# A change to a kernel

A Trainium2 kernel in Tile. Each change is traced through the code before it is run; then its result is given, and at the end why.

## The kernel

This version passes the check below. Parts that the changes do not touch are left out, as marked.

~~~python
import math
from contextlib import ExitStack
from functools import partial
import concourse.bass as bass
import concourse.tile as tile
from concourse import mybir
from concourse.masks import make_identity
from concourse._compat import with_exitstack
F32 = mybir.dt.float32
BF16 = mybir.dt.bfloat16
I32 = mybir.dt.int32
AF = mybir.ActivationFunctionType
ALU = mybir.AluOpType
AX = mybir.AxisListType
PSUM = bass.MemoryType.PSUM
DRAM = bass.MemoryType.DRAM
P = 128
H = 4
D = 32
BAND = 16
EPS = 1e-5
NEG = -1e38
NT = 4
GA = 8
GB = 16
RUN = 32
SAFE = 30.0
LARGE = 1e20
EXP_SET = "natural_log_exp_and_others"
class Consts:
    pass
def load_constants(ctx, tc, x, t_wiT, t_woT, f_wiT, f_woT, w1T, w2T, cols, rows):
    nc = tc.nc
    B, T, FB, C = x.shape
    k = Consts()
    k.NI = w1T.shape[1] // P
    const = ctx.enter_context(tc.tile_pool(name="const", bufs=1))
    k.const = const
    k.cols = const.tile([P, 16], F32, name="cols_sb")
    nc.sync.dma_start(k.cols, cols)
    k.rows = const.tile([P, 3, C], F32, name="rows_sb")
    for i in range(3):
        nc.sync.dma_start(k.rows[:, i, :], rows[i : i + 1, :].partition_broadcast(P).squeeze(1))
    def weight(src, n, name):
        t = const.tile([P, n], F32, name=name)
        nc.scalar.dma_start(t, src)
        return t
# ... lines 48 to 50 left out
    k.w2T = const.tile([P, k.NI, C], F32, name="w2T_sb")
    nc.scalar.dma_start(k.w2T, w2T.rearrange("(j p) c -> p j c", p=P))
    k.ident = const.tile([P, P], F32, name="ident")
    make_identity(nc, k.ident)
    k.mhalf = const.tile([P, NT], F32, name="mhalf")
    nc.vector.memset(k.mhalf, -0.5)
    dram = ctx.enter_context(tc.tile_pool(name="dram", bufs=1, space=DRAM))
    k.x1 = [dram.tile([T, FB, C], F32, name=f"x1_{b}") for b in range(B)]
    return k
def shifted_path(tc, k, x, out):
    nc = tc.nc
    B, T, FB, C = x.shape
    NI = k.NI
    NC_T = T // P
    scale = 1.0 / math.sqrt(D)
    with ExitStack() as ctx:
        gconst = ctx.enter_context(tc.tile_pool(name="gconst", bufs=1))
        xpool = ctx.enter_context(tc.tile_pool(name="gx", bufs=3))
        work = ctx.enter_context(tc.tile_pool(name="gwork", bufs=3))
        small = ctx.enter_context(tc.tile_pool(name="gsmall", bufs=6))
        ps_s = ctx.enter_context(tc.tile_pool(name="gps_s", bufs=2, space=PSUM))
        ps = ctx.enter_context(tc.tile_pool(name="gps", bufs=4, space=PSUM))
        ident_b = gconst.tile([P, P], BF16, name="ident_b")
        nc.vector.tensor_copy(ident_b, k.ident)
        mask_t = gconst.tile([P, 3, P], BF16, name="mask_t")
# ... lines 76 to 81 left out
        mask_f = gconst.tile([P, NT, P], BF16, name="mask_f")
# ... lines 83 to 89 left out
        for i in (2, 7):
            t = gconst.tile([P, 1], F32, name=f"bqs{i}")
            nc.vector.tensor_scalar_mul(t, k.cols[:, i : i + 1], scale)
            bqs.append(t)
        def col(i):
            return k.cols[:, i : i + 1]
        def norm_transposed(src, w_col, b_col):
            stats = small.tile([P, NT, 6], F32, name="stats")
            mv = small.tile([P, NT, 2], F32, name="mv")
# ... lines 99 to 101 left out
            rstd = small.tile([P, NT], F32, name="rstd")
            nc.gpsimd.tensor_scalar(rstd, mv[:, :, 1], EPS, None, ALU.add)
            nc.gpsimd.tensor_tensor(rstd, rstd, k.mhalf, ALU.pow)
            xh = work.tile([P, NT, C], F32, name="xh")
            xp = ps.tile([P, NT * P], F32, name="xp", tag="ps")
# ... lines 107 to 111 left out
            xnT = work.tile([P, NT * P], F32, name="xnT")
            nc.scalar.activation(xnT, xp, AF.Identity, bias=col(b_col), scale=col(w_col))
            return xnT
        def attention(src, dst, which, banks, mask, exp_after):
# ... lines 116 to 118 left out
            qp = ps.tile([P, NT * P], F32, name="qp", tag="ps")
            nc.tensor.matmul(qp, wi[:, 0:C], xnT, start=True, stop=True)
            qT = work.tile([P, NT * P], F32, name="qT")
            nc.scalar.activation(qT, qp, AF.Identity, bias=bqs[which], scale=scale)
            kp = ps.tile([P, NT * P], F32, name="kp", tag="ps")
            nc.tensor.matmul(kp, wi[:, C : 2 * C], xnT, start=True, stop=True)
            kT = work.tile([P, NT * P], F32, name="kT")
            nc.scalar.activation(kT, kp, AF.Identity, bias=col(c0 + 3), scale=1.0)
            vp = ps.tile([P, NT, C], F32, name="vp", tag="ps")
# ... lines 128 to 131 left out
            v = work.tile([P, NT, C], F32, name="v")
            nc.vector.tensor_copy(v, vp)
            pT = {}
            for bi, (rows_, _) in enumerate(banks):
                nb = sum(len(ks) for _, _, ks in rows_)
                nr = len(rows_)
                for hp in range(H // 2):
                    sp = ps_s.tile([P, 2, 512], F32, name="sp")
# ... lines 140 to 153 left out
                    nmax = small.tile([P, 2, nr], F32, name="nmax")
# ... lines 155 to 165 left out
                    p = work.tile([P, 2, nb * P], F32, name="p", tag="p")
                    rsum = small.tile([P, 2, nr], F32, name="rsum")
# ... lines 168 to 192 left out
                    for j in range(2):
                        tp = ps.tile([P, 512], F32, name="tp", tag="ps")
# ... lines 195 to 198 left out
                        t = work.tile([P, nb * P], F32, name="pT", tag="pT", bufs=6)
# ... lines 200 to 204 left out
            op = ps.tile([P, NT * P], F32, name="op", tag="ps")
# ... lines 206 to 215 left out
            oT = work.tile([P, NT * P], F32, name="oT")
            nc.scalar.activation(oT, op, AF.Identity, bias=col(c0 + 4), scale=1.0)
            yp = ps.tile([P, NT, C], F32, name="yp", tag="ps")
# ... lines 219 to 223 left out
        def order_act(ins, after):
            if after is not None:
                tc.add_manual_dep(
                    ins.ins, after.name,
                    mybir.DependencyInfo(mybir.DependencyClass.NoSync, mybir.DependencyReason.DATA),
                    reason="activation tables",
                )
# ... lines 231 to 235 left out
        for b in range(B):
            xv = x[b].rearrange("(o p) f c -> p o f c", p=P)
            x1v = k.x1[b].rearrange("(o p) f c -> p o f c", p=P)
            for f0 in range(0, FB, GA):
                xt = xpool.tile([P, GA, NC_T, C], F32, name="xt", tag="x")
                for o in range(NC_T):
                    nc.sync.dma_start(xt[:, :, o, :], xv[:, o, f0 : f0 + GA, :])
                for g in range(0, GA, seq_per):
                    cur = xt[:, g : g + seq_per].rearrange("p f o c -> p (f o) c")
                    rd = work.tile([P, NT, C], F32, name="rd")
# ... lines 246 to 255 left out
        for b in range(B):
            x1v = k.x1[b].rearrange("t f c -> f t c")
            outv = out[b].rearrange("t f c -> f t c")
            for t0 in range(0, T, GB):
                xt = xpool.tile([P, GB, C], F32, name="xb", tag="x")
                nc.sync.dma_start(xt, x1v[:, t0 : t0 + GB, :])
                x2 = xpool.tile([P, GB, C], F32, name="x2", tag="x2", bufs=2)
# ... lines 263 to 271 left out
                for g in range(0, GB, NT):
                    cur = x2[:, g : g + NT, :]
                    xnT = norm_transposed(lambda i: cur[:, i, :], 10, 11)
                    hT = work.tile([P, NI, NT * P], F32, name="hT", bufs=2)
                    for j in range(NI):
                        hp_ = ps.tile([P, NT * P], F32, name="hp", tag="ps")
# ... lines 278 to 281 left out
                    res = work.tile([P, NT, C], F32, name="res")
# ... lines 283 to 285 left out
                    zp = ps.tile([P, NT, C], F32, name="zp", tag="ps")
# ... lines 287 to 294 left out
def fold(tc, k):
    nc = tc.nc
    const = k.const
    C = P
    scale = 1.0 / math.sqrt(D)
    def col(i):
        return k.cols[:, i : i + 1]
    k.ones = const.tile([P, P], F32, name="ones")
    nc.vector.memset(k.ones, 1.0)
    k.wf, k.wn, k.bq, k.orow = [], [], [], []
    tests = const.tile([P, 6], F32, name="tests")
    with tc.tile_pool(name="foldp", bufs=2) as fp, tc.tile_pool(name="foldps", bufs=1, space=PSUM) as pp:
        for a in range(2):
            c0 = 5 * a
            wi, wo = k.wiT[a], k.woT[a]
            bp = pp.tile([P, 2], F32, name="bp")
            nc.tensor.matmul(bp[:, 0:1], wi[:, 0:C], col(c0 + 1), start=True, stop=True)
            nc.tensor.matmul(bp[:, 1:2], wi[:, 2 * C : 3 * C], col(c0 + 1), start=True, stop=True)
            bq = const.tile([P, 1], F32, name=f"bq{a}")
            nc.vector.tensor_scalar(bq, bp[:, 0:1], col(c0 + 2), scale, ALU.add, ALU.mult)
            bv = fp.tile([P, 1], F32, name="bv")
            nc.vector.tensor_tensor(bv, bp[:, 1:2], col(c0 + 4), ALU.add)
            wf = const.tile([P, 3 * C], F32, name=f"wf{a}")
            nc.vector.tensor_scalar(wf[:, 0:C], wi[:, 0:C], col(c0), scale, ALU.mult, ALU.mult)
            nc.vector.tensor_scalar(wf[:, C : 3 * C], wi[:, C : 3 * C], col(c0), None, ALU.mult)
            wn = const.tile([P, C], F32, name=f"wn{a}")
            nc.vector.tensor_scalar(wn, wo, -1.0, None, ALU.mult)
            bvb = fp.tile([P, P], F32, name="bvb")
            nc.vector.tensor_scalar(bvb, k.ones, bv, None, ALU.mult)
            op = pp.tile([P, C], F32, name="op")
            nc.tensor.matmul(op, bvb, wo, start=True, stop=True)
            orow = const.tile([P, C], F32, name=f"orow{a}")
            nc.vector.tensor_tensor(orow, op, k.rows[:, a, :], ALU.add)
            brp = pp.tile([1, P], F32, name="brp")
            nc.tensor.matmul(brp, bq, k.ident, start=True, stop=True)
            br = fp.tile([1, P], F32, name="br")
            nc.vector.tensor_copy(br, brp)
            gq = pp.tile([P, P], F32, name="gq")
            nc.tensor.matmul(gq, wf[:, 0:C], wf[:, 0:C], start=True, stop=False)
            nc.tensor.matmul(gq, br, br, start=False, stop=True)
            gk = pp.tile([P, P], F32, name="gk")
            nc.tensor.matmul(gk, wf[:, C : 2 * C], wf[:, C : 2 * C], start=True, stop=True)
            gs = fp.tile([P, P], F32, name="gs")
# ... lines 338 to 342 left out
            for j, w in ((1, wf[:, 2 * C : 3 * C]), (2, wo)):
                sq = fp.tile([P, P], F32, name="sq")
# ... lines 345 to 350 left out
        b1p = pp.tile([P, k.NI], F32, name="b1p")
# ... lines 352 to 355 left out
        k.b1 = const.tile([P, k.NI], F32, name="b1")
        nc.vector.tensor_tensor(k.b1, b1p, k.cols[:, 12 : 12 + k.NI], ALU.add)
        k.w1f = const.tile([P, k.NI * P], F32, name="w1f")
        nc.vector.tensor_scalar(k.w1f, k.w1T, col(10), None, ALU.mult)
        tp = pp.tile([P, 6], F32, name="tp")
        nc.tensor.matmul(tp, k.ones, tests, start=True, stop=True)
        ok = fp.tile([P, 6], F32, name="ok")
        for a in range(2):
            nc.vector.tensor_scalar(
                ok[:, 3 * a : 3 * a + 1], tp[:, 3 * a : 3 * a + 1], SAFE * SAFE / (C * (C + 1)), None, ALU.is_le
            )
            nc.vector.tensor_scalar(
                ok[:, 3 * a + 1 : 3 * a + 3], tp[:, 3 * a + 1 : 3 * a + 3], LARGE, None, ALU.is_le
            )
        allok = fp.tile([P, 1], F32, name="allok")
        nc.vector.tensor_reduce(allok, ok, AX.X, ALU.min)
        flag = const.tile([P, 1], I32, name="flag")
        nc.vector.tensor_copy(flag, allok)
    return nc.values_load(flag[0:1, 0:1], min_val=0, max_val=1)
def by_rows(t):
    return t.rearrange("p (t i q) -> p i t q", i=NT, q=D)
def by_tile(t):
    return t.rearrange("p (i t q) -> p i t q", i=NT, q=D)
class Group:
    def __init__(self, path, src, dst, before=None, store=None):
        self.path, self.src, self.dst = path, src, dst
        self.before, self.store = before, store
    def load(self):
        if self.before is not None:
            self.before()
    def bias(self):
        pass
    def statistics(self):
        path, vector = self.path, self.path.vector
        self.mv = path.small.tile([P, NT, 2], F32, name="mv", bufs=16)
        stats = path.small.tile([P, NT, 6], F32, name="stats")
        for i in range(NT):
            vector.bn_stats(stats[:, i, :], self.src()[:, i, :])
        for i in range(NT):
            vector.bn_aggr(self.mv[:, i, :], stats[:, i, :])
    def root(self):
        path, gpsimd = self.path, self.path.gpsimd
        self.rstd = path.small.tile([P, NT], F32, name="rstd", bufs=16)
        gpsimd.tensor_scalar(self.rstd, self.mv[:, :, 1], EPS, None, ALU.add)
        gpsimd.tensor_tensor(self.rstd, self.rstd, path.k.mhalf, ALU.pow)
    def normalize(self):
        path, vector = self.path, self.path.vector
        self.xh = path.work.tile([P, NT, P], F32, name="xh", bufs=2)
        for i in range(NT):
            vector.tensor_scalar(
                self.xh[:, i, :], self.src()[:, i, :], self.mv[:, i, 0:1], self.rstd[:, i : i + 1],
                ALU.subtract, ALU.mult,
            )
    def turn(self):
        path = self.path
        z = path.work.tile([P, H, P], F32, name="z", bufs=2)
        path.vector.transpose(
            z.rearrange("p c (t q) -> p c t q", q=D), self.xh.rearrange("p t (c q) -> p c t q", q=D)
        )
        self.turned = path.dram.tile([H, D, NT, P], F32, name="turned")
        for i in range(NT):
            path.nc.sync.dma_start(self.turned[:, :, i, :].rearrange("c a x -> a c x"), z[rows_of(i)])
    def fetch(self):
        path = self.path
        self.xnT = path.work.tile([P, NT * P], F32, name="xnT")
        path.nc.sync.dma_start(self.xnT, self.turned.rearrange("c a i x -> (c a) (i x)"))
    def first_half(self):
        pass
    def first_function(self):
        pass
    def first_mask(self):
        pass
    def second_half(self):
        pass
    def second_function(self):
        pass
    def second_mask(self):
        pass
    def last_sum(self):
        pass
    def queries_keys(self):
        pass
    def take_query(self):
        pass
    def take_key(self):
        pass
    def values(self):
        pass
    def take_values(self):
        pass
    def weigh(self):
        pass
    def invert(self):
        pass
    def divide(self):
        pass
    def output(self):
        pass
    def finish(self):
        pass
class Attention(Group):
    which = None
    def bias(self):
        self.path.gpsimd.tensor_tensor(
            self.dst(), self.src(), self.path.k.orow[self.which].unsqueeze(1).to_broadcast([P, NT, P]), ALU.add
        )
    def queries_keys(self):
        path = self.path
        wf = path.k.wf[self.which]
        self.qp = path.bank([P, NT * P], "qp")
        product(path, self.qp, wf[:, 0:P], self.xnT)
        self.kp = path.bank([P, NT * P], "kp")
        product(path, self.kp, wf[:, P : 2 * P], self.xnT)
    def take_query(self):
        path = self.path
        self.qT = path.work.tile([P, NT * P], F32, name="qT")
        path.scalar.activation(self.qT, self.qp, AF.Identity, bias=path.k.bq[self.which], scale=1.0)
    def take_key(self):
        path = self.path
        self.kT = path.work.tile([P, NT * P], F32, name="kT")
        path.scalar.copy(self.kT, self.kp)
    def values(self):
        path = self.path
        wv = path.k.wf[self.which][:, 2 * P : 3 * P]
        self.vp = path.bank([P, NT, P], "vp")
        for i in range(NT):
            product(path, self.vp[:, i], self.xnT[:, i * P : (i + 1) * P], wv)
    def take_values(self):
        path = self.path
        self.v = path.work.tile([P, NT, P], F32, name="v")
        path.scalar.copy(self.v, self.vp)
    def invert(self):
        path = self.path
        ln = path.work.tile([P, NT * P], F32, name="ln", bufs=2)
        path.scalar.activation(ln, self.rp, AF.Ln)
        self.r0 = path.work.tile([P, NT * P], F32, name="r0", bufs=2)
        path.scalar.activation(self.r0, ln, AF.Exp, scale=-1.0)
    def invert_exactly(self):
        self.r0 = None
        self.r = self.path.work.tile([P, NT * P], F32, name="ln", bufs=2)
        self.path.vector.reciprocal(self.r, self.rp)
    def divide(self):
        path, vector = self.path, self.path.vector
        if self.r0 is None:
            self.oT = path.work.tile([P, NT * P], F32, name="oT", bufs=2)
            u = path.work.tile([P, NT * P], F32, name="u", bufs=2)
            vector.tensor_tensor(by_rows(u), by_tile(self.op), by_tile(self.r), ALU.mult)
            vector.tensor_scalar(self.oT, u, -1.0, None, ALU.mult)
            return
        t = path.work.tile([P, NT * P], F32, name="t", bufs=2)
        vector.tensor_tensor(by_rows(t), by_tile(self.rp), by_tile(self.r0), ALU.mult)
        u = path.work.tile([P, NT * P], F32, name="u", bufs=2)
        vector.tensor_tensor(by_rows(u), by_tile(self.op), by_tile(self.r0), ALU.mult)
        self.oT = path.work.tile([P, NT * P], F32, name="oT", bufs=2)
        vector.scalar_tensor_tensor(self.oT, t, 2.0, u, ALU.subtract, ALU.mult)
    def output(self):
        path = self.path
        self.yp = path.bank([P, NT, P], "yp")
        for i in range(NT):
            product(path, self.yp[:, i], self.oT[:, i * P : (i + 1) * P], path.k.wn[self.which])
    def finish(self):
        self.path.vector.tensor_tensor(self.dst(), self.yp, self.dst(), ALU.add)
        if self.store is not None:
            self.store()
def rows_of(h):
    return slice(h * D, (h + 1) * D)
def product(path, out, weights, x):
    if not path.by_columns:
        path.tensor.matmul(out, weights, x, start=True, stop=True)
        return
    for c in range(P // D):
        path.tensor.matmul(out[rows_of(c)], weights[:, rows_of(c)], x, start=True, stop=True)
class OverTime(Attention):
    which = 0
    W = 3 * P
    def scores(self, s):
        path = self.path
        W, a = self.W, 2 * s * P
        self.sp = [path.bank([P, W], "sp") for h in range(H)]
        for h in range(H):
            r = rows_of(h)
            path.tensor.matmul(
                self.sp[h][:, 0 : 2 * P], self.kT[r, a : a + P], self.qT[r, a : a + 2 * P], start=True, stop=True
            )
        for h in range(H):
            r = rows_of(h)
            path.tensor.matmul(
                self.sp[h][:, 2 * P : W], self.kT[r, a + P : a + 2 * P], self.qT[r, a + P : a + 2 * P],
                start=True, stop=True,
            )
    def weights(self, s):
        path = self.path
        for h in range(H):
            path.scalar.activation(self.p[:, s, h, 0 : self.W], self.sp[h], AF.Exp)
    def mask(self, s):
        path = self.path
        for n in (2, 0):
            blk = self.block(s, n)
            path.gpsimd.affine_select(
                out=blk, in_=blk, compare_op=ALU.is_ge, fill=path.zero, base=0,
                pattern=[[0, H], [1, P]], channel_multiplier=-1,
            )
    def block(self, s, n):
        return self.p[:, s, :, n * P : (n + 1) * P]
    def add(self, engine, s):
        engine.tensor_tensor(self.block(s, 3), self.block(s, 1), self.block(s, 2), ALU.add)
    def first_half(self):
        self.p = self.path.work.tile([P, 2, H, self.W + P], F32, name="pt", tag="p", bufs=2)
        self.scores(0)
    def first_function(self):
        self.weights(0)
    def first_mask(self):
        self.mask(0)
        self.add(self.path.gpsimd, 0)
    def second_half(self):
        self.scores(1)
    def second_function(self):
        self.weights(1)
    def second_mask(self):
        self.mask(1)
    def last_sum(self):
        self.add(self.path.vector, 1)
    def weigh_one(self, op, s):
        path, p, v, W = self.path, self.p, self.v, self.W
        for h in range(H):
            r = rows_of(h)
            path.tensor.matmul(op[r, s, :], v[:, 2 * s, r], p[:, s, h, 0 : 2 * P], start=True, stop=False)
        for h in range(H):
            r = rows_of(h)
            path.tensor.matmul(
                op[r, s, P : 2 * P], v[:, 2 * s + 1, r], p[:, s, h, 2 * P : W], start=False, stop=True
            )
    def weigh(self):
        path = self.path
        op = path.bank([P, 2, 2 * P], "op")
        rp = path.bank([P, 2, 2 * P], "rp")
        self.weigh_one(op, 0)
        sums = self.p.rearrange("p s h (n q) -> p s h n q", q=P)[:, :, :, 0:4:3, :]
        for h in range(H):
            path.tensor.matmul(rp[rows_of(h), :, :], path.k.ones[:, 0:D], sums[:, :, h], start=True, stop=True)
        self.weigh_one(op, 1)
        self.op = op.rearrange("p s q -> p (s q)")
        self.rp = rp.rearrange("p s q -> p (s q)")
class OverBands(Attention):
    which = 1
    by_vector = 1
    def scores(self, heads):
        path = self.path
        self.sp = {h: path.bank([P, NT * P], "sp") for h in heads}
        for i in range(NT):
            c = slice(i * P, (i + 1) * P)
            for h in heads:
                r = rows_of(h)
                path.tensor.matmul(self.sp[h][:, c], self.kT[r, c], self.qT[r, c], start=True, stop=True)
    def first_function(self):
        for h in range(H):
            self.path.scalar.activation(self.p[:, h].rearrange("p i q -> p (i q)"), self.sp[h], AF.Exp)
    def first_mask(self):
        path = self.path
        for h in range(H - self.by_vector):
            blk = self.p[:, h]
            for s in (1, -1):
                path.gpsimd.affine_select(
                    out=blk, in_=blk, compare_op=ALU.is_ge, fill=path.zero, base=BAND,
                    pattern=[[0, NT], [-s, P]], channel_multiplier=s,
                )
    def second_mask(self):
        path = self.path
        for h in range(H - self.by_vector, H):
            blk = self.p[:, h]
            path.vector.tensor_tensor(blk, blk, path.band.unsqueeze(1).to_broadcast([P, NT, P]), ALU.mult)
    def first_half(self):
        self.p = self.path.work.tile([P, H, NT, P], F32, name="pf", tag="p", bufs=2)
        self.scores(range(H))
    def weigh(self):
        path = self.path
        self.rp = path.bank([P, NT * P], "rp")
        for h in range(H):
            path.tensor.matmul(
                self.rp[rows_of(h), :], path.k.ones[:, 0:D], self.p[:, h].rearrange("p i q -> p (i q)"),
                start=True, stop=True,
            )
        self.op = path.bank([P, NT * P], "op")
        for i in range(NT):
            c = slice(i * P, (i + 1) * P)
            for h in range(H):
                r = rows_of(h)
                path.tensor.matmul(self.op[r, c], self.v[:, i, r], self.p[:, h, i, :], start=True, stop=True)
class FeedForward(Group):
    def bias(self):
        path = self.path
        path.gpsimd.tensor_tensor(
            self.dst(), self.src(), path.k.rows[:, 2:3, :].to_broadcast([P, NT, P]), ALU.add
        )
    def hidden(self, js):
        path = self.path
        for j in js:
            self.hp[j] = path.bank([P, NT * P], "hp")
            path.tensor.matmul(self.hp[j], path.k.w1f[:, j * P : (j + 1) * P], self.xnT, start=True, stop=True)
    def gelus(self, js):
        path = self.path
        for j in js:
            path.scalar.activation(
                by_rows(self.hT[:, j, :]), by_tile(self.hp[j]), AF.Gelu,
                bias=path.k.b1[:, j : j + 1], scale=1.0,
            )
    def first_half(self):
        self.hp = {}
        self.hT = self.path.work.tile([P, self.path.k.NI, NT * P], F32, name="hT")
        self.hidden((0, 1))
    def first_function(self):
        self.gelus((0, 1))
    def second_half(self):
        self.hidden((2, 3))
    def second_function(self):
        self.gelus((2, 3))
    def weigh(self):
        path, NI = self.path, self.path.k.NI
        self.zp = path.bank([P, NT, P], "zp")
        for i in range(NT):
            for j in range(NI):
                path.tensor.matmul(
                    self.zp[:, i], self.hT[:, j, i * P : (i + 1) * P], path.k.w2T[:, j, :],
                    start=(j == 0), stop=(j == NI - 1),
                )
    def divide(self):
        self.path.vector.tensor_tensor(self.dst(), self.zp, self.dst(), ALU.add)
        self.store()
class InOrder:
    def __init__(self, tc, engine):
        self.tc, self.engine = tc, engine
    def __getattr__(self, name):
        emit = getattr(self.engine, name)
        def pinned(*args, **kwargs):
            return self.tc.keep_in_program_order(emit(*args, **kwargs))
        return pinned
class BoundedPath:
    def __init__(self, ctx, tc, k):
        self.tc, self.nc, self.k = tc, tc.nc, k
        self.xpool = ctx.enter_context(tc.tile_pool(name="xpool", bufs=3))
        self.work = ctx.enter_context(tc.tile_pool(name="work", bufs=3))
        self.small = ctx.enter_context(tc.tile_pool(name="small", bufs=6))
        self.ps = ctx.enter_context(tc.tile_pool(name="ps", bufs=8, space=PSUM))
        self.tensor, self.vector = InOrder(tc, tc.nc.tensor), InOrder(tc, tc.nc.vector)
        self.scalar, self.gpsimd = InOrder(tc, tc.nc.scalar), InOrder(tc, tc.nc.gpsimd)
        self.dram = ctx.enter_context(tc.tile_pool(name="turns", bufs=3, space=DRAM))
        self.zero = 0.0
        once = ctx.enter_context(tc.tile_pool(name="once", bufs=1))
        self.band = once.tile([P, P], F32, name="band")
        tc.nc.gpsimd.memset(self.band, 1.0)
        for s in (1, -1):
            tc.nc.gpsimd.affine_select(
                out=self.band, in_=self.band, compare_op=ALU.is_ge, fill=0.0, base=BAND,
                pattern=[[-s, P]], channel_multiplier=s,
            )
    def bank(self, shape, name):
        return self.ps.tile(shape, F32, name=name, tag="ps")
    @staticmethod
    def of_times(ap, i, f):
        o = ap.shape[0] // P
        return ap.rearrange("(o t q) f c -> o q t f c", o=o, q=D)[i % o][:, :, f]
    @staticmethod
    def of_bands(ap, a, n):
        return ap[a : a + n].rearrange("t (m q) c -> q (t m) c", q=D)
    def quad(self, held, name, bufs):
        held[name] = self.xpool.tile([P, NT, NT, P], F32, name=name, tag=name, bufs=bufs)
    def groups(self, x, out):
        nc, k = self.nc, self.k
        B, T, FB, C = x.shape
        NC_T = T // P
        for b in range(B):
            for f0 in range(0, FB, GA):
                held = {}
                def load(g, f0=f0, b=b, held=held):
                    if g == 0:
                        self.quad(held, "x", 4)
                    for i in range(2 * g, min(2 * g + 2, NT)):
                        f = f0 + i // NC_T * NT
                        nc.sync.dma_start(held["x"][rows_of(i)], self.of_times(x[b], i, slice(f, f + NT)))
                def store(g, f0=f0, b=b, held=held):
                    for i in range(NT if g % 2 else 0):
                        f = f0 + i // NC_T * NT + g
                        nc.sync.dma_start(
                            self.of_times(k.x1[b], i, slice(f - 1, f + 1)), held["res"][rows_of(i), :, g - 1 : g + 1]
                        )
                def part(name, g, held=held):
                    if name == "res" and name not in held:
                        self.quad(held, "res", 2)
                    return held[name][:, :, g]
                for g in range(NT):
                    yield OverTime(self, partial(part, "x", g), partial(part, "res", g), partial(load, g), partial(store, g))
        for b in range(B):
            for r0 in range(0, T, RUN):
                run = []
                for t0 in range(r0, r0 + RUN, GB):
                    held = {}
                    def load(g, t0=t0, b=b, held=held):
                        if g == 0:
                            self.quad(held, "x", 4)
                            self.quad(held, "x2", 2 * RUN // GB)
                        for i in range(2 * g, min(2 * g + 2, NT)):
                            nc.sync.dma_start(
                                held["x"][rows_of(i)].rearrange("q g t c -> q (g t) c"),
                                self.of_bands(k.x1[b], t0 + NT * i, NT),
                            )
                    def store(g, t0=t0, b=b, held=held):
                        for i in range(NT if g % 2 else 0):
                            nc.sync.dma_start(
                                self.of_bands(out[b], t0 + NT * i + g - 1, 2),
                                held["res"][rows_of(i), g - 1 : g + 1].rearrange("q g t c -> q (g t) c"),
                            )
                    def part(name, g, held=held):
                        if name == "res" and name not in held:
                            self.quad(held, "res", 2)
                        return held[name][:, g]
                    run += [(g, part, load, store) for g in range(NT)]
                for g, part, load, _ in run:
                    yield OverBands(self, partial(part, "x", g), partial(part, "x2", g), partial(load, g))
                for g, part, _, store in run:
                    yield FeedForward(self, partial(part, "x2", g), partial(part, "res", g), None, partial(store, g))
    def run(self, x, out):
        groups = list(self.groups(x, out))
        def do(n, *names):
            if 0 <= n < len(groups):
                for name in names:
                    getattr(groups[n], name)()
        def at(n, kind):
            return 0 <= n < len(groups) and isinstance(groups[n], kind)
        def do_at(n, kind, *names):
            if at(n, kind):
                do(n, *names)
        A = RUN // NT
        self.scalar.preload_act_table_set(EXP_SET)
        for n in range(-11, len(groups) + 2):
            feeds = [at(n - 2 + i, FeedForward) for i in range(5)]
            bands = [at(n - 2 + i, OverBands) for i in range(5)]
            turn = feeds[2] and bands[1]
            self.by_columns = at(n - 1, Attention)
            do(n + 11, "load")
            do_at(n + 4, OverTime, "statistics")
            if bands[2] and feeds[1]:
                self.scalar.preload_act_table_set(EXP_SET)
            do_at(n + 4, FeedForward, "root")
            do(n, "first_half", "first_function", "first_mask")
            if turn:
                do(n, "second_half", "second_function")
            do_at(n + 2, Attention, "fetch")
            do_at(n + 1, FeedForward, "fetch")
            do_at(n + 2, FeedForward, "normalize", "turn")
            do_at(n + 3, Attention, "normalize", "turn")
            do_at(n + 4, OverTime, "root")
            if bands[2]:
                do(n, "second_mask")
            do(n - 1, "weigh")
            do(n - 1, "invert_exactly" if turn else "invert")
            if bands[2] or turn:
                do(n - 2, "output", "finish")
            do(n - 1, "divide")
            do_at(n + 5, FeedForward, "statistics")
            if not turn:
                do(n, "second_half", "second_function")
            if not bands[2]:
                do(n, "second_mask", "bias")
                do_at(n + A, OverBands, "bias")
                if at(n - 1, FeedForward) and at(n - 2, OverBands):
                    do_at(n + A - 1, OverBands, "statistics", "root")
                if not turn:
                    do_at(n + A, OverBands, "statistics", "root")
            do(n + 1, "queries_keys", "take_query", "take_key")
            if not bands[2] and not turn:
                do(n - 2, "output", "finish")
            do(n + 1, "values", "take_values")
            do(n, "last_sum")
def bounded_path(tc, k, x, out):
    with ExitStack() as ctx:
        BoundedPath(ctx, tc, k).run(x, out)
@with_exitstack
def conv_seq_kernel(
    ctx: ExitStack,
    tc: tile.TileContext,
    x: bass.AP,
# ... lines 837 to 845 left out
):
    k = load_constants(ctx, tc, x, t_wiT, t_woT, f_wiT, f_woT, w1T, w2T, cols, rows)
    bounded = fold(tc, k)
    with tc.If(bounded > 0) as cmp:
# ... lines 850 to 852 left out
def kernel(**inputs):
# ... lines 854 to 857 left out
    C = a["x"].shape[-1]
    columns = []
    for k in ("t", "f"):
        columns += [a[f"ln_{k}_w"], a[f"ln_{k}_b"], *a[f"{k}_bi"].reshape(3, C)]
    columns += [a["ln_n_w"], a["ln_n_b"], *a["b1"].reshape(-1, C)]
    arrays = {
        "x": a["x"],
# ... lines 865 to 873 left out
    arrays = {f"in_{k}": np.ascontiguousarray(v) for k, v in arrays.items()}
    nc = bacc.Bacc("TRN2", target_bir_lowering=False, num_devices=1)
    args = [
        nc.dram_tensor(k, v.shape, mybir.dt.from_np(v.dtype), kind="ExternalInput").ap()
        for k, v in arrays.items()
    ]
    args.append(nc.dram_tensor("out", a["x"].shape, F32, kind="ExternalOutput").ap())
    with tile.TileContext(nc, schedule_with_timeline_sim=True) as tc:
        conv_seq_kernel(tc, *args)
    r = run_bass_kernel_spmd(nc, [arrays], core_ids=[0])
    return r.results[0]["out"]
~~~

## The check

Each version is built for the chip and then run in the instruction-level simulator with its race detector on. The run must end, and the outputs must be finite and agree with the reference within bounds. A version can fail by a data race, a semaphore race, a deadlock, NaN or inf, wrong values, a read of memory that it has not written, or a refusal by the build. The simulator fills memory that was never written with NaN and refuses most reads of bytes that still belong to an earlier tile. Tile gives a tile its slot at its first write; tiles of one tag take their slots in the order in which the code first writes them, while other ready work may be reordered; a deadlock over slots is found when the kernel is built. The race detector takes semaphore waits and drains, with what follows from them, as order. Queue order serves between TensorE's matmuls and transposes, except in the row-tile case below; on another engine it does not order a compute instruction's write after an earlier compute instruction's read, whatever the distance. It also counts as data races, when nothing orders them, two engines on one PSUM bank and 32-partition quadrant, reads included; two matmuls from different row tiles of one tiling mode into one bank and quadrant; and two Pool instructions in which different Q7 cores both read or both write the same 16 partitions, the cores being counted from each operand's start partition. A wait on an engine's compute instruction covers its earlier compute instructions. Most reads of SBUF or PSUM bytes last written under another tensor's name are refused, padding included.

## Change 1, to the kernel above

~~~diff
--- before.py
+++ after.py
@@ -431,8 +431,6 @@
         pass
     def second_mask(self):
         pass
-    def last_sum(self):
-        pass
     def queries_keys(self):
         pass
     def take_query(self):
@@ -455,6 +453,7 @@
         pass
 class Attention(Group):
     which = None
+    place = {}
     def bias(self):
         self.path.gpsimd.tensor_tensor(
             self.dst(), self.src(), self.path.k.orow[self.which].unsqueeze(1).to_broadcast([P, NT, P]), ALU.add
@@ -462,9 +461,9 @@
     def queries_keys(self):
         path = self.path
         wf = path.k.wf[self.which]
-        self.qp = path.bank([P, NT * P], "qp")
+        self.qp = path.bank([P, NT * P], "qp", self.place.get("qp"))
         product(path, self.qp, wf[:, 0:P], self.xnT)
-        self.kp = path.bank([P, NT * P], "kp")
+        self.kp = path.bank([P, NT * P], "kp", self.place.get("kp"))
         product(path, self.kp, wf[:, P : 2 * P], self.xnT)
     def take_query(self):
         path = self.path
@@ -477,12 +476,12 @@
     def values(self):
         path = self.path
         wv = path.k.wf[self.which][:, 2 * P : 3 * P]
-        self.vp = path.bank([P, NT, P], "vp")
+        self.vp = path.bank([P, NT, P], "vp", self.place.get("vp"))
         for i in range(NT):
             product(path, self.vp[:, i], self.xnT[:, i * P : (i + 1) * P], wv)
     def take_values(self):
         path = self.path
-        self.v = path.work.tile([P, NT, P], F32, name="v")
+        self.v = path.work.tile([P, NT, P], F32, name="v", bufs=4)
         path.scalar.copy(self.v, self.vp)
     def invert(self):
         path = self.path
@@ -510,7 +509,7 @@
         vector.scalar_tensor_tensor(self.oT, t, 2.0, u, ALU.subtract, ALU.mult)
     def output(self):
         path = self.path
-        self.yp = path.bank([P, NT, P], "yp")
+        self.yp = path.bank([P, NT, P], "yp", self.place.get("yp"))
         for i in range(NT):
             product(path, self.yp[:, i], self.oT[:, i * P : (i + 1) * P], path.k.wn[self.which])
     def finish(self):
@@ -527,75 +526,87 @@
         path.tensor.matmul(out[rows_of(c)], weights[:, rows_of(c)], x, start=True, stop=True)
 class OverTime(Attention):
     which = 0
-    W = 3 * P
-    def scores(self, s):
-        path = self.path
-        W, a = self.W, 2 * s * P
-        self.sp = [path.bank([P, W], "sp") for h in range(H)]
-        for h in range(H):
-            r = rows_of(h)
-            path.tensor.matmul(
-                self.sp[h][:, 0 : 2 * P], self.kT[r, a : a + P], self.qT[r, a : a + 2 * P], start=True, stop=True
-            )
-        for h in range(H):
-            r = rows_of(h)
-            path.tensor.matmul(
-                self.sp[h][:, 2 * P : W], self.kT[r, a + P : a + 2 * P], self.qT[r, a + P : a + 2 * P],
-                start=True, stop=True,
-            )
-    def weights(self, s):
-        path = self.path
-        for h in range(H):
-            path.scalar.activation(self.p[:, s, h, 0 : self.W], self.sp[h], AF.Exp)
-    def mask(self, s):
-        path = self.path
-        for n in (2, 0):
-            blk = self.block(s, n)
-            path.gpsimd.affine_select(
-                out=blk, in_=blk, compare_op=ALU.is_ge, fill=path.zero, base=0,
-                pattern=[[0, H], [1, P]], channel_multiplier=-1,
-            )
-    def block(self, s, n):
-        return self.p[:, s, :, n * P : (n + 1) * P]
+    early, late = (1, 2), (0, 3)
+    def root(self):
+        path, vector = self.path, self.path.vector
+        var = self.mv[:, :, 1]
+        ln = path.small.tile([P, NT], F32, name="lnv")
+        path.scalar.activation(ln, var, AF.Ln, bias=path.eps)
+        y = path.small.tile([P, NT], F32, name="y")
+        path.scalar.activation(y, ln, AF.Exp, scale=-0.5)
+        t = path.small.tile([P, NT], F32, name="vy")
+        vector.scalar_tensor_tensor(t, var, EPS, y, ALU.add, ALU.mult)
+        vector.scalar_tensor_tensor(t, t, -0.5, y, ALU.mult, ALU.mult)
+        self.rstd = path.small.tile([P, NT], F32, name="rstd", bufs=16)
+        vector.scalar_tensor_tensor(self.rstd, t, 1.5, y, ALU.add, ALU.mult)
+    def first_tiles(self):
+        path = self.path
+        self.p0 = path.work.tile([P, 2, H, 2 * P], F32, name="p0", tag="p", bufs=3)
+        self.s0 = {h: path.bank([P, 2, 2 * P], "sp", path.banks[f"a{h}"]) for h in range(H)}
+    def second_tiles(self):
+        path = self.path
+        self.p1 = path.work.tile([P, 2, H, 2, P], F32, name="p1", tag="h", bufs=2)
+        self.s1 = {h: path.bank([P, 2, P], "sp", path.banks[f"b{h}"]) for h in range(H)}
+    def first_scores(self, h, s):
+        r, a = rows_of(h), 2 * s * P
+        self.path.tensor.matmul(
+            self.s0[h][:, s], self.kT[r, a : a + P], self.qT[r, a : a + 2 * P], start=True, stop=True
+        )
+    def second_scores(self, h, s):
+        r, a = rows_of(h), (2 * s + 1) * P
+        self.path.tensor.matmul(
+            self.s1[h][:, s], self.kT[r, a : a + P], self.qT[r, a : a + P], start=True, stop=True
+        )
+    def first_weights(self, heads):
+        for h in heads:
+            self.path.scalar.activation(self.p0[:, :, h], self.s0[h], AF.Exp)
+    def second_weights(self):
+        for h in self.late + self.early:
+            self.path.scalar.activation(self.p1[:, :, h, 0], self.s1[h], AF.Exp)
+    def mask(self, blk):
+        path = self.path
+        path.gpsimd.affine_select(
+            out=blk, in_=blk, compare_op=ALU.is_ge, fill=path.zero, base=0,
+            pattern=[[0, 2], [0, H], [1, P]], channel_multiplier=-1,
+        )
+    def mask_first(self):
+        self.mask(self.p0[:, :, :, 0:P])
+    def mask_second(self):
+        self.mask(self.p1[:, :, :, 0])
     def add(self, engine, s):
-        engine.tensor_tensor(self.block(s, 3), self.block(s, 1), self.block(s, 2), ALU.add)
-    def first_half(self):
-        self.p = self.path.work.tile([P, 2, H, self.W + P], F32, name="pt", tag="p", bufs=2)
-        self.scores(0)
-    def first_function(self):
-        self.weights(0)
-    def first_mask(self):
-        self.mask(0)
-        self.add(self.path.gpsimd, 0)
-    def second_half(self):
-        self.scores(1)
-    def second_function(self):
-        self.weights(1)
-    def second_mask(self):
-        self.mask(1)
-    def last_sum(self):
-        self.add(self.path.vector, 1)
-    def weigh_one(self, op, s):
-        path, p, v, W = self.path, self.p, self.v, self.W
-        for h in range(H):
-            r = rows_of(h)
-            path.tensor.matmul(op[r, s, :], v[:, 2 * s, r], p[:, s, h, 0 : 2 * P], start=True, stop=False)
-        for h in range(H):
-            r = rows_of(h)
-            path.tensor.matmul(
-                op[r, s, P : 2 * P], v[:, 2 * s + 1, r], p[:, s, h, 2 * P : W], start=False, stop=True
-            )
+        engine.tensor_tensor(self.p1[:, s, :, 1], self.p1[:, s, :, 0], self.p0[:, s, :, P : 2 * P], ALU.add)
     def weigh(self):
-        path = self.path
-        op = path.bank([P, 2, 2 * P], "op")
-        rp = path.bank([P, 2, 2 * P], "rp")
-        self.weigh_one(op, 0)
-        sums = self.p.rearrange("p s h (n q) -> p s h n q", q=P)[:, :, :, 0:4:3, :]
-        for h in range(H):
-            path.tensor.matmul(rp[rows_of(h), :, :], path.k.ones[:, 0:D], sums[:, :, h], start=True, stop=True)
-        self.weigh_one(op, 1)
+        path, v = self.path, self.v
+        rp = path.bank([P, 2, 2, P], "rp", path.banks["a1"])
+        for n in range(2):
+            for h in range(H):
+                w = self.p1[:, :, h, 1] if n else self.p0[:, :, h, 0:P]
+                path.tensor.matmul(rp[rows_of(h), :, n], path.k.ones[:, 0:D], w, start=True, stop=True)
+        op = path.bank([P, 2, 2 * P], "op", path.banks["a2"])
+        for s in range(2):
+            for h in range(H):
+                r = rows_of(h)
+                path.tensor.matmul(op[r, s, :], v[:, 2 * s, r], self.p0[:, s, h], start=True, stop=False)
+            for h in range(H):
+                r = rows_of(h)
+                path.tensor.matmul(
+                    op[r, s, P : 2 * P], v[:, 2 * s + 1, r], self.p1[:, s, h, 0], start=False, stop=True
+                )
         self.op = op.rearrange("p s q -> p (s q)")
-        self.rp = rp.rearrange("p s q -> p (s q)")
+        self.rp = rp.rearrange("p s n q -> p (s n q)")
+def time_scores(old, new):
+    if new is not None:
+        new.first_tiles()
+    if old is not None:
+        old.second_tiles()
+    for h, second, s in (
+        (0, 1, 0), (1, 0, 0), (2, 0, 0), (3, 1, 0), (0, 1, 1), (3, 1, 1), (0, 0, 0), (3, 0, 0),
+        (1, 0, 1), (2, 0, 1), (0, 0, 1), (3, 0, 1), (1, 1, 0), (2, 1, 0), (1, 1, 1), (2, 1, 1),
+    ):
+        if second and old is not None:
+            old.second_scores(h, s)
+        if not second and new is not None:
+            new.first_scores(h, s)
 class OverBands(Attention):
     which = 1
     by_vector = 1
@@ -625,7 +636,7 @@
             blk = self.p[:, h]
             path.vector.tensor_tensor(blk, blk, path.band.unsqueeze(1).to_broadcast([P, NT, P]), ALU.mult)
     def first_half(self):
-        self.p = self.path.work.tile([P, H, NT, P], F32, name="pf", tag="p", bufs=2)
+        self.p = self.path.work.tile([P, H, NT, P], F32, name="pf", tag="p", bufs=3)
         self.scores(range(H))
     def weigh(self):
         path = self.path
@@ -661,7 +672,7 @@
             )
     def first_half(self):
         self.hp = {}
-        self.hT = self.path.work.tile([P, self.path.k.NI, NT * P], F32, name="hT")
+        self.hT = self.path.work.tile([P, self.path.k.NI, NT * P], F32, name="hT", tag="h", bufs=2)
         self.hidden((0, 1))
     def first_function(self):
         self.gelus((0, 1))
@@ -695,12 +706,16 @@
         self.xpool = ctx.enter_context(tc.tile_pool(name="xpool", bufs=3))
         self.work = ctx.enter_context(tc.tile_pool(name="work", bufs=3))
         self.small = ctx.enter_context(tc.tile_pool(name="small", bufs=6))
-        self.ps = ctx.enter_context(tc.tile_pool(name="ps", bufs=8, space=PSUM))
+        self.ps = ctx.enter_context(tc.tile_pool(name="ps", bufs=1, space=PSUM))
+        self.next_bank = 0
+        self.banks = dict(zip(("a1", "a2", "b0", "b3", "a0", "a3", "b1", "b2"), range(8)))
         self.tensor, self.vector = InOrder(tc, tc.nc.tensor), InOrder(tc, tc.nc.vector)
         self.scalar, self.gpsimd = InOrder(tc, tc.nc.scalar), InOrder(tc, tc.nc.gpsimd)
         self.dram = ctx.enter_context(tc.tile_pool(name="turns", bufs=3, space=DRAM))
         self.zero = 0.0
         once = ctx.enter_context(tc.tile_pool(name="once", bufs=1))
+        self.eps = once.tile([P, 1], F32, name="eps")
+        tc.nc.vector.memset(self.eps, EPS)
         self.band = once.tile([P, P], F32, name="band")
         tc.nc.gpsimd.memset(self.band, 1.0)
         for s in (1, -1):
@@ -708,8 +723,10 @@
                 out=self.band, in_=self.band, compare_op=ALU.is_ge, fill=0.0, base=BAND,
                 pattern=[[-s, P]], channel_multiplier=s,
             )
-    def bank(self, shape, name):
-        return self.ps.tile(shape, F32, name=name, tag="ps")
+    def bank(self, shape, name, i=None):
+        if i is None:
+            i, self.next_bank = self.next_bank, (self.next_bank + 1) % 8
+        return self.ps.tile(shape, F32, name=name, tag=f"ps{i}")
     @staticmethod
     def of_times(ap, i, f):
         o = ap.shape[0] // P
@@ -790,25 +807,45 @@
             feeds = [at(n - 2 + i, FeedForward) for i in range(5)]
             bands = [at(n - 2 + i, OverBands) for i in range(5)]
             turn = feeds[2] and bands[1]
+            old, new = (groups[i] if at(i, OverTime) else None for i in (n, n + 1))
             self.by_columns = at(n - 1, Attention)
             do(n + 11, "load")
-            do_at(n + 4, OverTime, "statistics")
             if bands[2] and feeds[1]:
                 self.scalar.preload_act_table_set(EXP_SET)
             do_at(n + 4, FeedForward, "root")
+            do_at(n + 4, OverTime, "root")
             do(n, "first_half", "first_function", "first_mask")
+            if old is not None or new is not None:
+                time_scores(old, new)
+                b = self.banks
+                Attention.place = dict(yp=b["b0"], qp=b["b3"], kp=b["b1"], vp=b["b2"])
+            else:
+                Attention.place = {}
+            if new is not None:
+                new.first_weights(new.early)
+            if old is not None:
+                old.second_weights()
+                old.mask_second()
             if turn:
                 do(n, "second_half", "second_function")
-            do_at(n + 2, Attention, "fetch")
+            do_at(n + 3, OverTime, "fetch")
+            do_at(n + 2, OverBands, "fetch")
             do_at(n + 1, FeedForward, "fetch")
             do_at(n + 2, FeedForward, "normalize", "turn")
-            do_at(n + 3, Attention, "normalize", "turn")
-            do_at(n + 4, OverTime, "root")
+            do_at(n + 3, OverBands, "normalize", "turn")
+            do_at(n + 4, OverTime, "normalize", "turn")
+            do_at(n + 5, OverTime, "statistics")
             if bands[2]:
                 do(n, "second_mask")
             do(n - 1, "weigh")
             do(n - 1, "invert_exactly" if turn else "invert")
-            if bands[2] or turn:
+            if new is not None:
+                new.first_weights(new.late)
+                new.mask_first()
+            if old is not None:
+                old.add(self.gpsimd, 0)
+                old.add(self.vector, 1)
+            if bands[2] or turn or old is not None:
                 do(n - 2, "output", "finish")
             do(n - 1, "divide")
             do_at(n + 5, FeedForward, "statistics")
@@ -821,11 +858,17 @@
                     do_at(n + A - 1, OverBands, "statistics", "root")
                 if not turn:
                     do_at(n + A, OverBands, "statistics", "root")
-            do(n + 1, "queries_keys", "take_query", "take_key")
-            if not bands[2] and not turn:
+            do_at(n + 2, OverTime, "queries_keys", "take_query", "take_key")
+            do_at(n + 1, OverBands, "queries_keys", "take_query", "take_key")
+            if not bands[2] and not turn and old is None:
                 do(n - 2, "output", "finish")
-            do(n + 1, "values", "take_values")
-            do(n, "last_sum")
+            do_at(n + 2, OverTime, "values", "take_values")
+            do_at(n + 1, OverBands, "values", "take_values")
+            if old is not None or new is not None:
+                b = self.banks
+                self.banks = dict(
+                    a0=b["a1"], b1=b["a2"], a1=b["b0"], a2=b["b3"], a3=b["b1"], b2=b["b2"], b0=b["a0"], b3=b["a3"]
+                )
 def bounded_path(tc, k, x, out):
     with ExitStack() as ctx:
         BoundedPath(ctx, tc, k).run(x, out)
~~~

### Trace

1. Hunks in order.
- `last_sum` is dropped from `Group`; `Attention.place` is added; `qp`, `kp`, `vp`, `yp` take a bank index from it; `v` gets 4 slots.
- `OverTime` is rewritten: new `root` (small tiles `lnv`, `y`, `vy`), `p0` (tag `p`, 3 slots), `p1` (tag `h`, 2 slots), `s0` in `a0..a3`, `s1` in `b0..b3`, `rp` in `a1`, `op` in `a2`.
- `time_scores` interleaves the matmuls of two groups.
- `pf` gets 3 slots; `hT` moves to tag `h`, 2 slots.
- The PSUM pool becomes eight one-slot tags `ps0..ps7`; `eps` is added; `bank` takes an index or a rolling `next_bank`.
- `run`: `OverTime` stages move one trip earlier; `self.banks` is permuted each trip that has an `old` or a `new`.

2. SBUF per partition. Tag `p`: `pt` was 2·4·512·4 = 16 KiB × 2 = 32 KiB. Now `p0` and `pf` are 8 KiB × 3 = 24 KiB. With NI = 4, `hT` was 8 KiB × 3; tag `h` is 8 KiB × 2. `v` adds 2 KiB. The net change is −14 KiB plus a few small tiles, so space is no issue.

3. Bank permutation. Start: a1=0, a2=1, b0=2, b3=3, a0=4, a3=5, b1=6, b2=7. The new dict draws on a1, a2, b0, b3, b1, b2, a0, a3, each once, so it stays a permutation. After the first active trip (n=−1): a0=0, b1=1, a1=2, a2=3, a3=6, b2=7, b0=4, b3=5.

4. A middle trip n. With one slot per tag, each tile's readers must come before the next tile's first write.
- a1: `s0[1]`, read by `first_weights(early)`, then `rp` of n−1, read by `invert` and `divide`. It becomes a0 next trip.
- a2: `s0[2]`, early, then `op`, read by `divide`. It becomes b1.
- a0, a3: `s0[0]`, `s0[3]`, read by `first_weights(late)`; next use is next trip as b0, b3.
- b0: `s1[0]`, read in `second_weights`, then `yp`, read by `finish` directly after.
- b3, b1, b2: `s1`, then `qp`, `kp`, `vp`, each read by its `take_*` in the same trip.
Every read is traced before the next write of its tag. All four engines are pinned by `InOrder`, so each wait points backwards in the program and no cycle forms.

5. Row tiles. The score matmuls read `self.kT[r, ...]` with K = 32, so head h is row tile h. Inside `time_scores`, a tile `s0[h]` or `s1[h]` is written only by row tile h, and the eight tiles have eight banks. Can a bank see two row tiles across trips? a1 holds `s0[1]`, then `rp`, then `s0[0]`. Each handover waits on the previous tile's release, which follows ScalarE or VectorE reads that themselves waited on the matmuls. Semaphore order covers it.

6. Accumulation bits. `rp` [P,2,2,P] is 2 KiB; its eight matmuls are all `start=True, stop=True`, and the Trainium skill, "PSUM — Partial Sum Buffer", states that this flag clears bits, not data, so n=1 leaves the n=0 columns intact. For `op`, s=0: `start=True` writes columns 0..255 in quadrant h, then `start=False` adds onto 128..255, whose bits are set. Only after that does s=1 clear the bits. The group of s=0 is finished by then.

7. Values. `s0[h][:, s]` is key block 2s against query blocks 2s and 2s+1; `s1[h][:, s]` is key block 2s+1 against query block 2s+1, the blocks of the old `scores`. Masks go on `p0[..., 0:P]` and `p1[:, :, :, 0]`, both diagonal; the three-entry pattern matches the shape [P,2,H,P]. `add` writes `p1[:, s, :, 1]` = masked second block + unmasked `p0[..., P:2P]`; s=0 on GpSimd and s=1 on VectorE write disjoint bytes in trip n, and `weigh` reads them in trip n+1. `rp` flattened as (s n q) equals the old (s q) layout. All bytes of `p0`, `p1`, `rp`, `op` are written.

8. `root`. y ≈ (v+eps)^−0.5 from Ln and Exp; t = (v+eps)·y, then −0.5·t·y, then (t+1.5)·y: one Newton step. `path.eps` is memset in `__init__` before any read. Ln and Exp share `EXP_SET`, loaded before the loop. Stage order for group g: `load` at g−11, `statistics` g−5, `root`, `normalize`, `turn` g−4, `fetch` g−3, projections g−2, first scores g−1, second scores g, `weigh` g+1, `output` g+2. Each attribute exists before use.

9. SBUF slots. `v`: written end of g−2, last read g+1: four live, 4 slots. `qT`, `kT`: written end of g−2, last read start of g; 3 slots suffice. `p0`: written g−1, read g+1; the write for g+2 falls in trip g+1 before that read, so three are live, 3 slots. `p1`: written g, read g+1; 2 slots. `hT`: written n, read n+1; 2 slots. `bias(g)` writes `dst` in trip g, ahead of `finish` in g+2.

10. Transition, last `OverTime` group L. Trip L−1: new=L; `queries_keys` of L+1 is skipped, being neither case at that n. Trip L: new=None, `old` set; `OverBands` L+1 projects into b3, b1, b2 after `s1` is read, consumed in the trip. Its `normalize` runs at L−2 and needs `statistics`, done at trip L+1−A = L−7 where `bands[2]` is false. `xnT`: L+1 is fetched at L−1, with 3 slots free of conflict. The `z` and `turned` order skips one trip and stays in group order.

11. Trip L+1. `old` and `new` are None, so `place = {}`. `first_half` takes `ps0..ps3` by `next_bank`; all eight banks were read out by the end of trip L (`rp`, `op` by `divide(L−1)`), and `first_function` reads the four at once. `weigh(L)` then takes two named banks; `invert` reads `rp`. Does a rolling tile collide? `output(L−1)` runs next, since `bands[2]` holds, and takes `ps4` before `divide(L)` reads `rp` and `op`. If a1 or a2 equals 4, the `yp` matmuls wait on `divide`, while `finish`, ahead of `divide` on the pinned VectorE, waits on `yp`: a deadlock.

12. Which banks? Per rotation the content moves a1→a0→b0→a1 and a2→b1→a3→b3→a2; b2 is fixed. The a1 cycle holds banks {0, 4, 2}, the a2 cycle {1, 6, 5, 3}. So a2 is never 4. For a1: 0 at start, 2 after one rotation, 4 after two, period 3. Rotations run for n = −1..L, that is N+1 for N `OverTime` groups. The deadlock needs N+1 ≡ 2, N ≡ 1 mod 3. N = B·(FB/8)·4; the `of_bands` layout puts FB = 128, so N = 64·B. B=1 gives 64 ≡ 1: deadlock. B=2 gives 128 ≡ 2: a1=0, clean. B=4 gives 256 ≡ 1: deadlock. B is not printed. With `seq_per` and NC_T = 2, T = 256.

13. If a1 is 0 or 2: `qp`, `kp`, `vp` take `ps5..ps7` after `divide`, and later trips roll over eight banks in the old allocation order, each tile read before its tag returns.

14. Weighing. No race, unwritten read or wrong value was found. The one fault is the `ps4` cycle of step 11, certain at build when B ≡ 1 mod 3 and absent otherwise. The printed lines do not fix B. For B = 2, 3 or 8 the permutation leaves a1 off bank 4, and `a0=b["a1"] ... a1=b["b0"]` closes that access. The forecast leans on the batch size alone; a pass is slightly favoured, with deadlock the alternative.

Verdict before the run: it passes the check (chance of passing: 50 in 100).

### Result

The version passed the check.

## Why change 1 passed

A near version failed with a data race:

~~~text
PsumBankConflict: PSUM bank conflict (core 0): PE WRITE(sp_455) and the earlier PE WRITE(sp_455) both use PSUM bank 6, partitions 0-31, and nothing orders them: the earlier instruction is PE instruction #44 and engine PE is only synchronized with PE instructions through #35. PSUM collision: two Tensor Engine matmuls from different row tiles (stationary operands at SBUF partitions 0 and 32, tiling mode 32x128) write the same PSUM bank quadrant (partitions 0-127 and 0-127) without ordering. The PE array runs different row tiles of one tiling mode concurrently; on trn2 this is NRT error 1004 (PSUM_COLLISION) at 4 or more fp32 columns per matmul and silently wrong sums at 1-2 columns.
[cut]
~~~

From that version to this one (the hunks that bear on the fault; 8 others are left out):

~~~diff
--- before.py
+++ after.py
@@ -542,9 +543,9 @@
         path = self.path
         self.p0 = path.work.tile([P, 2, H, 2 * P], F32, name="p0", tag="p", bufs=3)
-        self.s0 = {h: path.bank([P, 2, 2 * P], "sp") for h in self.early + self.late}
+        self.s0 = {h: path.bank([P, 2, 2 * P], "sp", path.banks[f"a{h}"]) for h in range(H)}
     def second_tiles(self):
         path = self.path
         self.p1 = path.work.tile([P, 2, H, 2, P], F32, name="p1", tag="h", bufs=2)
-        self.s1 = [path.bank([P, 2, 2, P], "sp") for _ in range(2)]
+        self.s1 = {h: path.bank([P, 2, P], "sp", path.banks[f"b{h}"]) for h in range(H)}
     def first_scores(self, h, s):
         r, a = rows_of(h), 2 * s * P
@@ -555,5 +556,5 @@
         r, a = rows_of(h), (2 * s + 1) * P
         self.path.tensor.matmul(
-            self.s1[h // 2][:, h % 2, s], self.kT[r, a : a + P], self.qT[r, a : a + P], start=True, stop=True
+            self.s1[h][:, s], self.kT[r, a : a + P], self.qT[r, a : a + P], start=True, stop=True
         )
     def first_weights(self, heads):
@@ -561,8 +562,6 @@
             self.path.scalar.activation(self.p0[:, :, h], self.s0[h], AF.Exp)
     def second_weights(self):
-        for i in range(2):
-            self.path.scalar.activation(
-                self.p1[:, :, 2 * i : 2 * i + 2, 0].rearrange("p s h q -> p h s q"), self.s1[i], AF.Exp
-            )
+        for h in self.late + self.early:
+            self.path.scalar.activation(self.p1[:, :, h, 0], self.s1[h], AF.Exp)
     def mask(self, blk):
         path = self.path
@@ -708,5 +707,7 @@
         self.work = ctx.enter_context(tc.tile_pool(name="work", bufs=3))
         self.small = ctx.enter_context(tc.tile_pool(name="small", bufs=6))
-        self.ps = ctx.enter_context(tc.tile_pool(name="ps", bufs=8, space=PSUM))
+        self.ps = ctx.enter_context(tc.tile_pool(name="ps", bufs=1, space=PSUM))
+        self.next_bank = 0
+        self.banks = dict(zip(("a1", "a2", "b0", "b3", "a0", "a3", "b1", "b2"), range(8)))
         self.tensor, self.vector = InOrder(tc, tc.nc.tensor), InOrder(tc, tc.nc.vector)
         self.scalar, self.gpsimd = InOrder(tc, tc.nc.scalar), InOrder(tc, tc.nc.gpsimd)
@@ -723,6 +724,8 @@
                 pattern=[[-s, P]], channel_multiplier=s,
             )
-    def bank(self, shape, name):
-        return self.ps.tile(shape, F32, name=name, tag="ps")
+    def bank(self, shape, name, i=None):
+        if i is None:
+            i, self.next_bank = self.next_bank, (self.next_bank + 1) % 8
+        return self.ps.tile(shape, F32, name=name, tag=f"ps{i}")
     @staticmethod
     def of_times(ap, i, f):
~~~

The riskiest place is `time_scores`. Its matmuls take `self.kT[r, a : a + P]` with `r = rows_of(h)`, so head h is row tile h, and each writes all 128 partitions. The message states the rule, and the Trainium skill, "PSUM — Partial Sum Buffer", agrees: different row tiles of one tiling mode must not write one bank and quadrant without synchronisation.

The near version wrote `self.s1[h // 2][:, h % 2, s]`, two heads per bank. The message names one tile, `sp_455`, with stationary operands at partitions 0 and 32. Those are heads 0 and 1, and the only `sp` tile that both write is `self.s1[0]`. Heads 2 and 3 shared `self.s1[1]` likewise; no message shows that pair.

The passing version holds through ``self.s1 = {h: path.bank([P, 2, P], "sp", path.banks[f"b{h}"]) for h in range(H)}``. With `s0`, that makes eight tiles on eight one-slot tags, one head each. A bank passes to another head only after its tile has been read and released. The original `scores` was safe the same way, with one `sp` per head.

The rolling index also stays clear. Group 0's `qp`, `kp` and `vp` leave `next_bank` at 3. In the first `OverBands` trip the scores take `ps3` to `ps6` and `yp` takes `ps7`, which is `b2`, never `a1` or `a2`. The chip was not run.

The trace in hindsight. The forecast was right. Step 5 decided it.

Step 11, "takes `ps0..ps3`" and "takes `ps4`", is false. At n=−2 `place` is empty, so group 0's `qp`, `kp`, `vp` advance `next_bank` to 3. The scores take `ps3` to `ps6` and `yp` takes `ps7`.

Steps 12 and 14, "B=1 gives 64 ≡ 1: deadlock" and "certain at build when B ≡ 1 mod 3", are false: neither cycle holds bank 7, so that deadlock arises for no B.

Step 13, "`ps5..ps7`": they take `ps0` to `ps2`.

Step 9, `v` "four live": three, since `weigh` of g precedes `take_values` of g+3.

Step 1, "`OverTime` stages move one trip earlier", holds only in part: `root` stays at `n + 4`, and the second scores, `weigh` and `output` keep their trips. Step 12's FB = 128 and T = 256 follow from the printed loads; only B is not printed. The build found no slot deadlock.

To carry over. When the K=32 matmuls of several heads are repacked into PSUM, check that each bank is written by one row tile until its tile is released. Where fixed banks are mixed with a rolling index, count that index from the prologue trips.
